# A change to a kernel

A Trainium2 kernel in raw Bass. Each change is traced through the code before it is run; then its result is given, and at the end why.

## The inputs

The reference program's inputs, by name, type and shape:

~~~text
L0_attn_x: float32 [2, 2048, 128]
L0_attn_w_dw: float32 [128, 3]
L0_attn_w_pw: float32 [128, 128]
L0_attn_w_qkv: float32 [384, 128]
L0_attn_w_o: float32 [128, 128]
L0_attn_w_gate: float32 [128, 128]
L0_attn_b_gate: float32 [128]
L0_attn_ln_g: float32 [128]
L0_attn_ln_b: float32 [128]
L0_attn_w_moe_gate: float32 [4, 128]
L0_attn_w1: float32 [4, 512, 128]
L0_attn_b1: float32 [4, 512]
L0_attn_w2: float32 [4, 128, 512]
L0_attn_b2: float32 [4, 128]
L0_ffn_router_w: float32 [16, 128]
L0_ffn_bias_gu: float32 [16, 512]
L0_ffn_bias_down: float32 [16, 128]
L0_ffn_blocks_gu: int32 [16, 512, 64]
L0_ffn_scales_gu: int32 [16, 512, 4]
L0_ffn_blocks_down: int32 [16, 128, 128]
L0_ffn_scales_down: int32 [16, 128, 8]
L1_attn_W_q: float32 [128, 128]
L1_ffn_Wqkv: float32 [6, 128, 3072]
L1_ffn_q_scale: float32 [6, 64]
L1_ffn_k_scale: float32 [6, 64]
L1_ffn_Wo: float32 [6, 1024, 128]
L1_ffn_ln_g: float32 [6, 128]
L1_ffn_ln_b: float32 [6, 128]
L1_ffn_W1: float32 [6, 128, 682]
L1_ffn_b1: float32 [6, 682]
L1_ffn_W2: float32 [6, 341, 128]
L1_ffn_b2: float32 [6, 128]
~~~

## The kernel

This version passes the check below. Parts that the changes do not touch are left out, as marked.

~~~python
from contextlib import ExitStack
import concourse.bass as bass
import numpy as np
from concourse import mybir
ALU = mybir.AluOpType
ACT = mybir.ActivationFunctionType
AX = mybir.AxisListType
F32 = mybir.dt.float32
F32R = mybir.dt.float32r
BF16 = mybir.dt.bfloat16
I32 = mybir.dt.int32
P = 128
# ... lines 13 to 20 left out
RSQRT_MAGIC = 0x5F3759DF
# ... lines 22 to 26 left out
    def sb(self, name, shape, dtype=F32):
        return self.ctx.enter_context(self.nc.sbuf_tensor(f"{self.tag}_{name}", list(shape), dtype))
    def bank(self, name, dtype=F32):
        return self.ctx.enter_context(self.nc.psum_tensor(f"{self.tag}_{name}_ps", [P, 512], dtype))
    def sem(self, name):
        semaphore = self.nc.alloc_semaphore(f"{self.tag}_{name}")
        self.taken.append(semaphore)
        return semaphore
# ... lines 35 to 37 left out
    nc.all_engine_barrier()
def upto(index, per=1, k=0):
    return index * per + (k + 1)
RSQRT_STEPS = 11
def rsqrt_step(nc, vec, i, x, y, t, magic, steps, done, waits_met):
    if i:
        vec.wait_ge(steps, done + i)
    if i == 0:
        nc.vector.tensor_scalar(y.bitcast(I32), x.bitcast(I32), 1, -1, ALU.logical_shift_right,
                                ALU.bitwise_xor).then_inc(steps, 1)
    elif i == 1:
        vec.sem_inc(waits_met)
        nc.vector.tensor_tensor(t.bitcast(I32), y.bitcast(I32), magic, ALU.add).then_inc(steps, 1)
    else:
        a, b = (t, y) if (i - 2) // 3 % 2 == 0 else (y, t)
        if (i - 2) % 3 == 0:
            nc.vector.tensor_tensor(b, a, a, ALU.mult).then_inc(steps, 1)
        elif (i - 2) % 3 == 1:
# ... lines 56 to 61 stand in the diff
def normalise_rows(nc, ctx, tag, x, xn, xT, ident, even_first=False, scale=None, bias=None):
    m = Memory(nc, ctx, tag)
    stats = m.sb("stats", [P, N_TILES, 6])
    mv = m.sb("mv", [P, N_TILES, 2])
    ve = m.sb("var_eps", [P, N_TILES])
    rstd = m.sb("rstd", [P, N_TILES])
    tmp = m.sb("tmp", [P, N_TILES])
    magic = m.sb("magic", [P, N_TILES], I32)
    banks = [m.bank(f"T{i}") for i in range(4)]
    magic_set, stat, steps, waits_met, rows_ready, T_ps, T_out = (
        m.sem(s) for s in ("magic_set", "stat", "steps", "waits_met", "rows_ready", "T_ps", "T_out"))
    with nc.Block() as block:
        @block.vector
        def _(v):
            nc.vector.memset(magic[:], RSQRT_MAGIC + 1).then_inc(magic_set, 1)
            for n in range(N_TILES):
                nc.vector.bn_stats(stats[:, n, :], x[:, n, :]).then_inc(stat, 1)
            v.wait_ge(stat, N_TILES)
# ... lines 80 to 82 left out
            nc.vector.tensor_scalar(ve[:], mv[:, :, 1], LN_EPS, None, ALU.add).then_inc(stat, 1)
            v.wait_ge(stat, 2 * N_TILES + 1)
            v.wait_ge(magic_set, 1)
            rsqrt_steps(nc, v, ve[:], rstd[:], tmp[:], magic[:], steps, 0, waits_met)
            v.wait_ge(steps, RSQRT_STEPS)
            for n in range(N_TILES):
                dst, src = xn[:, n, :], x[:, n, :]
                if even_first:
                    dst = dst.rearrange("p (two k) -> p k two", two=2)
                    src = src.rearrange("p (k two) -> p k two", two=2)
# ... lines 93 to 104 left out
        def _(act):
            for g in range(GROUPS):
                act.wait_ge(T_ps, g + 1)
                for t in range(G4):
                    src = banks[g % 4][:, t * P:(t + 1) * P]
                    if scale is None:
                        ins = nc.scalar.activation(xT(G4 * g + t), src, ACT.Copy)
                    else:
                        ins = nc.scalar.activation(xT(G4 * g + t), src, ACT.Identity, scale=scale, bias=bias)
                    ins.then_inc(T_out, 1)
def add_normalised(nc, ctx, tag, x, y):
# ... lines 116 to 121 left out
    magic = m.sb("magic", [P, N_TILES], I32)
    magic_set, stat, steps, waits_met, scaled, summed = (
        m.sem(s) for s in ("magic_set", "stat", "steps", "waits_met", "scaled", "summed"))
    with nc.Block() as block:
        @block.vector
        def _(v):
            nc.vector.memset(magic[:], RSQRT_MAGIC + 1).then_inc(magic_set, 1)
# ... lines 129 to 134 left out
            nc.vector.tensor_scalar(ve[:], mv[:, :, 1], LN_EPS, None, ALU.add).then_inc(stat, 1)
            v.wait_ge(stat, 2 * N_TILES + 1)
            v.wait_ge(magic_set, 1)
            rsqrt_steps(nc, v, ve[:], rstd[:], tmp[:], magic[:], steps, 0, waits_met)
            v.wait_ge(steps, RSQRT_STEPS)
# ... lines 140 to 142 left out
            for g in range(GROUPS):
# ... lines 144 to 147 left out
                nc.vector.tensor_tensor(x[:, sl, :], x[:, sl, :], y[:, sl, :], ALU.add).then_inc(summed, 1)
# ... lines 149 to 153 left out
class Fp4Decoder:
# ... lines 155 to 158 left out
    def __init__(self, nc, m, w, wgu, wdn):
        self.nc, self.w, self.wgu, self.wdn = nc, w, wgu, wdn
        cols = self.GU_COLS + self.DN_COLS
        self.blk = m.sb("fp4_blocks", [P, 2, cols], I32)
        self.scl = m.sb("fp4_scales", [P, 2, cols], I32)
        self.nib = m.sb("fp4_nibble", [P, self.GU_COLS], I32)
        self.cod = m.sb("fp4_code", [P, self.GU_COLS], I32)
        self.sgn = m.sb("fp4_sign", [P, self.GU_COLS], I32)
        self.sc = m.sb("fp4_signed_scale", [P, self.GU_COLS], I32)
        self.mag = m.sb("fp4_magnitude", [P, self.GU_COLS])
        self.in_dma = [m.sem("fp4_in_dma0"), m.sem("fp4_in_dma1")]
        self.step, self.decoded, self.waits_met = m.sem("fp4_step"), m.sem("fp4_decoded"), m.sem("fp4_waits_met")
    def load(self, sp, g, par):
        w, blk, scl, sem = self.w, self.blk, self.scl, self.in_dma[par]
# ... lines 173 to 203 left out
    def codes(self, v, g, before, par, nibbles, first, n):
        nc, step, base = self.nc, self.step, g * self.STEPS
# ... lines 206 to 209 left out
        before = before + len(nibbles)
# ... lines 211 to 218 left out
        nc.vector.tensor_scalar(mag, cod, 2.0, -8.0, ALU.mult, ALU.add).then_inc(step, 1)
    def values(self, v, g, before, n, dst):
        nc, step, base = self.nc, self.step, g * self.STEPS
# ... lines 222 to 224 left out
        nc.vector.scalar_tensor_tensor(mag, cod, -2.0, mag, ALU.add, ALU.max).then_inc(step, 1)
# ... lines 226 to 231 left out
def fp4_experts(nc, w, x, ident, wgu, wdn):
    with ExitStack() as ctx:
# ... lines 234 to 239 left out
        with ExitStack() as c1:
# ... lines 241 to 245 left out
            with ExitStack() as c2, nc.Block() as block:
# ... lines 247 to 308 left out
                def _(v):
# ... lines 310 to 317 left out
                    nc.vector.tensor_scalar(den[:], e2[:], 1.0, None, ALU.add).then_inc(step, 1)
# ... lines 319 to 333 left out
                    nc.vector.tensor_tensor(comb[:], comb[:], hot[:], ALU.add).then_inc(combined, 1)
# ... lines 335 to 339 left out
        with ExitStack() as c2, nc.Block() as block:
# ... lines 341 to 351 left out
            def _(pool):
                with pool.Fori(0, EXPERTS // 2) as i:
                    for par in range(2):
                        pool.wait_ge(up_ps, (i * 2 + par) * 16 + 16)
                        for q in range(4):
                            src = wgu[:, bass.ds(i * 2 + par, 1), (q // 2) * FE:(q // 2 + 1) * FE]
                            src = src.rearrange("p e (k two) -> p (e k) two", two=2)[:, :, q % 2]
# ... lines 359 to 392 left out
            def _(act):
                nc.scalar.nop().then_inc(silu_done, 2)
                with act.Fori(0, EXPERTS // 2) as i:
                    for par in range(2):
                        for g in range(GROUPS):
                            s = (i * 2 + par) * 8 + g
                            for c in range(2):
                                act.wait_ge(gate_ps, s * 2 + (c + 1))
                                act.wait_ge(h_ready, s * 2 + (c + 1))
                                nc.scalar.activation(sil[:, c, :], gate[c][:], ACT.Silu,
                                                     bias=bias_slot[par][:, c:c + 1]).then_inc(silu_done, 1)
            @block.vector
            def _(v):
# ... lines 406 to 408 left out
                def hidden(i, par, g, c):
# ... lines 410 to 413 left out
                    nc.vector.scalar_tensor_tensor(h[:, g % 2, c, :], up[c][:], bias_slot[par][:, 2 + c:3 + c],
                                                   sil[:, c, :], ALU.add, ALU.mult).then_inc(h_ready, 1)
                def combine(i, par, g):
                    s = (i * 2 + par) * 8 + g
                    v.wait_ge(down_ps, s + 3)
                    for t in range(G4):
                        n = G4 * g + t
                        ins = nc.vector.scalar_tensor_tensor(y[:, n, :], dn[g % 2][:, t * D:(t + 1) * D],
                                                             comb[:, n, bass.ds(i * 2 + par, 1)], y[:, n, :], ALU.mult, ALU.add)
# ... lines 423 to 439 left out
AC = AF // P
# ... lines 441 to 453 left out
def conv_attention_mixture(nc, w, x, ident, fp4_w, wgu, wdn):
    with ExitStack() as ctx:
        m = Memory(nc, ctx, "a")
        x1 = m.sb("x1", [P, N_TILES, D])
        with ExitStack() as c1:
# ... lines 459 to 475 left out
            with ExitStack() as c2, nc.Block() as block:
# ... lines 477 to 490 left out
                def _(v):
# ... lines 492 to 495 left out
                    with v.Fori(0, GROUPS // 2) as i:
                        for par in range(2):
# ... lines 498 to 501 left out
                            for k in (1, 2):
                                v.wait_ge(conv, g * 3 + k)
                                nc.vector.scalar_tensor_tensor(cv[:, par], src(k), wdw[:, k:k + 1], cv[:, par], ALU.mult, ALU.add
                                                               ).then_inc(conv, 1)
                            v.wait_ge(d_ps, g + 1)
                            nc.vector.tensor_tensor(x1T[:, :, bass.ds(g * (2 * P) + 1, 2 * P)],
                                                    db[par][:].rearrange("p (b t) -> p b t", b=B), src(2), ALU.add).then_inc(d_out, 1)
                            v.wait_ge(t_ps, g + 3)
                            rows = x1[:, bass.ds(g * G4, G4), :]
                            nc.vector.tensor_tensor(rows, tb[par][:].rearrange("p (t d) -> p t d", t=G4), rows, ALU.add).then_inc(t_out, 1)
# ... lines 512 to 526 left out
            with ExitStack() as c2, nc.Block() as block:
# ... lines 528 to 555 left out
                names = ("zeroed tile_ready delta_ready qkv_ps gate_ps tanh_done cos_done sin_done roped floored exped "
                         "phi_ready v_ready qkT_ps qT_ready qx_ready kx_ready s_ps masked num_ps upd_ps upd_masked "
                         "state_ready den_ready rden_ready at_ready aT_ps aT_ready o_ps gated x2_ready waits_met")
                (zeroed, tile_ready, delta_ready, qkv_ps, gate_ps, tanh_done, cos_done, sin_done, roped, floored, exped,
# ... lines 560 to 632 left out
                def _(act):
# ... lines 634 to 636 left out
                    def from_projection(u, b):
# ... lines 638 to 641 left out
                        nc.scalar.activation(th[:, b, :], vg_b[:, 0:D], ACT.Tanh, scale=0.5).then_inc(tanh_done, 1)
                        act.wait_ge(floored, u + 1)
# ... lines 644 to 662 left out
                def _(v):
# ... lines 664 to 670 left out
                    def phis(u, j, b):
# ... lines 672 to 676 left out
                        src4 = qk_b[:, 0:2 * D].rearrange("p (h d two) -> p h d two", d=AD // 2, two=2)
                        dst4 = rs[:, b, :].rearrange("p (h d two) -> p h d two", d=AD // 2, two=2)
                        for s in range(2):
                            tab = rope[:, 1, bass.ds(j, 1), :].rearrange("p j (d two) -> p j d two", two=2)[:, :, :, s]
# ... lines 681 to 683 left out
                        nc.vector.tensor_tensor(rc[:, b, :], rc[:, b, :], rs[:, b, :], ALU.add).then_inc(roped, 1)
                        v.wait_ge(roped, u + 1)
                        nc.vector.tensor_scalar(neg[:, b, :], rc[:, b, :], 0.0, None, ALU.min).then_inc(floored, 1)
                    def phis_end(u, b):
                        v.wait_ge(exped, u + 1)
                        nc.vector.scalar_tensor_tensor(phi[:, b, :], rc[:, b, :], 0.0, neg[:, b, :], ALU.max, ALU.add
# ... lines 690 to 692 left out
                    def tile(j, b, more=True):
# ... lines 694 to 707 left out
                        nc.vector.tensor_tensor(state[:, b, :], state[:, b, :], upd[:], ALU.add).then_inc(state_ready, 1)
                        v.wait_ge(num_ps, u + 1)
                        n3 = num_b[:, 0:W].rearrange("p (h c) -> p h c", c=VW)
                        nc.vector.tensor_scalar(den[:], n3[:, :, AD], 1e-6, None, ALU.add).then_inc(den_ready, 1)
# ... lines 712 to 720 left out
                        nc.vector.scalar_tensor_tensor(gt[:], th[:, b, :], 1.0, o_b[:, 0:D], ALU.add, ALU.mult).then_inc(gated, 1)
# ... lines 722 to 724 left out
                        nc.vector.scalar_tensor_tensor(row, gt[:], 0.5, row, ALU.mult, ALU.add).then_inc(x2_ready, 1)
# ... lines 726 to 730 left out
        with ExitStack() as c1:
# ... lines 732 to 739 left out
            with ExitStack() as c3:
# ... lines 741 to 755 left out
                with ExitStack() as c2:
                    normalise_rows(nc, c2, "ao", x1, h, lambda n: hT[:, n, :], ident, scale=gb[:, 0:1], bias=gb[:, 1:2])
                with ExitStack() as c2, nc.Block() as block:
# ... lines 759 to 804 left out
                    def _(v):
                        lb3 = lb[:, 0:N_TILES * AE].rearrange("p (n e) -> p n e", e=AE)
                        v.wait_ge(lg_ps, 1)
                        nc.vector.tensor_reduce(mx[:], lb3, AX.X, ALU.max).then_inc(step, 1)
# ... lines 809 to 819 left out
                        nc.vector.tensor_reduce(sm[:], gw[:], AX.X, ALU.add).then_inc(step, 1)
# ... lines 821 to 824 left out
                        for g in range(GROUPS):
                            v.wait_ge(y_ps, g + 1)
                            rows = x1[:, G4 * g:G4 * g + G4, :]
                            nc.vector.tensor_tensor(rows, yb[g % 2][:].rearrange("p (t d) -> p t d", t=G4), rows, ALU.add).then_inc(y_out, 1)
            with ExitStack() as c2, nc.Block() as block:
# ... lines 830 to 863 left out
                def _(act):
                    nc.scalar.nop().then_inc(hid_ready, 4)
                    with act.Fori(0, GROUPS) as g:
                        for e in range(AE):
                            act.wait_ge(dn_ps, g * AE + (e + 1))
                            for c in range(AC):
                                act.wait_ge(up_ps, g * (AE * AC) + (e * AC + c + 1))
                                nc.scalar.activation(hid[:, e % 2, c, :], up[c][:], ACT.Silu,
                                                     bias=b1[:, e * AC + c:e * AC + c + 1]).then_inc(hid_ready, 1)
                @block.vector
                def _(v):
# ... lines 875 to 877 left out
                    with v.Fori(0, GROUPS // 2) as i:
                        for par in range(2):
                            g = i * 2 + par
                            for e in range(AE):
                                v.wait_ge(dn_ps, g * AE + (e + 3))
                                v.wait_ge(added, g * AE + (e + 2))
                                for t in range(G4):
                                    row = x1[:, bass.ds(g * G4 + t, 1), :].rearrange("p n d -> p (n d)")
                                    wt = gw[:, bass.ds(g * G4 + t, 1), e]
                                    ins = nc.vector.scalar_tensor_tensor(row, dn[e % 2][:, t * D:(t + 1) * D], wt, row, ALU.mult, ALU.add)
# ... lines 888 to 952 left out
HEADS = 16
HD = 64
INNER = HEADS * HD
WINDOW = 32
PAIRS = HEADS // 2
# ... lines 958 to 961 left out
def rotary_constants():
    f = np.float32
    half = np.arange(0, HD, 2, dtype=f)
    inv_freq = (f(1.0) / f(10000.0) ** (half / f(HD))).astype(f)
# ... lines 966 to 968 left out
    base = ((half + f(0.4 * HD)) / f(1.4 * HD)).astype(f).astype(np.float64)
    power = ((np.arange(T) % P) - P // 2) / (WINDOW // 2)
    scale = base[None, :] ** power[:, None]
    two = lambda a: np.concatenate([a, a], -1)
    sign = np.concatenate([-np.ones(HD // 2), np.ones(HD // 2)])
    tabs = np.stack([two(cos * scale) * 8.0, two(sin * scale) * sign * 8.0,
                     two(cos / scale), two(sin / scale) * sign])
    tabs = tabs.reshape(4, J, P, HD).transpose(2, 0, 1, 3).astype(f)
    step = two((base ** (P / (WINDOW // 2)))[None, :])[0]
# ... lines 978 to 987 left out
def windowed_transformer(nc, w, x_outer, out):
    ctx = ExitStack()
    with ctx:
# ... lines 991 to 1002 left out
        tabs = m.sb("tables", [P, 4, (J + 1) * HD])
        qks = m.sb("qk_scale", [P, 4, HD])
        decay = m.sb("decay", [P, 1])
        mask = m.sb("mask", [P, 2, 2 * KEYS], BF16)
        ident = m.sb("ident", [P, P])
        identb = m.sb("identb", [P, P], BF16)
        magic = m.sb("magic", [P, 2 * HEADS], I32)
        kexp = [m.sb(f"k_expanded{b}", [P, PAIRS, 2, KEYS]) for b in range(B)]
        vals = [m.sb(f"v{b}", [P, 2, INNER]) for b in range(B)]
        act_t = m.sb("actT", [P, 2, 3, G4 * P])
        A = [m.bank("A0"), m.bank("A1")]
        T0, O0 = m.bank("T0"), m.bank("O0")
        S = [m.bank("S0"), m.bank("S1")]
        PT = [m.bank("PT0"), m.bank("PT1")]
        init = m.sem("init")
        waits_met = m.sem("waits_met")
        x_ln = m.sem("x_ln")
        xcur = m.sb("x_tile", [P, D])
        xh = m.sb("xT_hi", [P, P], F32R)
        xl = m.sb("xT_lo", [P, P], F32R)
# ... lines 1023 to 1029 stand in the diff
        nmax = m.sb("neg_max", [P, HEADS])
        nmx = m.sb("neg_max_scaled", [P, HEADS])
        pr = m.sb("probs", [P, 2, 2, KEYS])
        den = m.sb("den", [P, HEADS])
        rden = m.sb("inv_den", [P, HEADS])
        pT = m.sb("probsT", [P, 2, 2 * P])
        pTh = m.sb("probsT_before", [P, 2, 2 * WINDOW])
        o_n = m.sb("attn", [P, INNER])
        oT = m.sb("attnT", [P, PAIRS, P])
        fst = m.sb("ff_stats", [P, G4, 6])
        fmv = m.sb("ff_mv", [P, 2, G4, 2])
        fve = m.sb("ff_ve", [P, G4])
        frs = m.sb("ff_rstd", [P, 2, G4])
        frt = m.sb("ff_tmp", [P, G4])
        xn = m.sb("ff_xn", [P, G4, D])
        fx = m.sb("ff_xT", [P, G4 * P])
        fxh = m.sb("ff_xT_hi", [P, G4 * P], F32R)
        fxl = m.sb("ff_xT_lo", [P, G4 * P], F32R)
        gl = o_n[:].rearrange("p (c t) -> p c t", c=2)
        table_probe = m.sb("table_probe", [1, 1])
        probed = m.sem("probed")
        shift_main = m.sem("shift_main")
        shift_row = m.sem("shift_row")
        w_dma = m.sem("w_dma")
        wo_dma = m.sem("wo_dma")
        small_dma = m.sem("small_dma")
        tab_dma = m.sem("tab_dma")
        w_hi, w_lo = m.sem("w_hi"), m.sem("w_lo")
        tab_ready = m.sem("tab_ready")
        w1_hi, w1_lo = m.sem("w1_hi"), m.sem("w1_lo")
        x_tile_ready = m.sem("x_tile_ready")
        xT_ps = m.sem("xT_ps")
        xh_ready, xl_ready = m.sem("xh_ready"), m.sem("xl_ready")
        proj_ps, proj_copied, proj_squared = m.sem("proj_ps"), m.sem("proj_copied"), m.sem("proj_squared")
# ... lines 1064 to 1069 stand in the diff
        qk_T_ps = m.sem("qk_T_ps")
        q_T_ready = m.sem("q_T_ready")
        k_T_low, k_T_high = m.sem("k_T_low"), m.sem("k_T_high")
        k_before = m.sem("k_before")
        scores_ps, max_done, exp_done = m.sem("scores_ps"), m.sem("max_done"), m.sem("exp_done")
        pT_ps, pTh_ready = m.sem("pT_ps"), m.sem("pTh_ready")
        pT_first, pT_second = m.sem("pT_first"), m.sem("pT_second")
        pv_ps = m.sem("pv_ps")
        rden_ready, attn_ready = m.sem("rden_ready"), m.sem("attn_ready")
        aT_ps, aT_ready = m.sem("aT_ps"), m.sem("aT_ready")
        wo_ps, resid_a = m.sem("wo_ps"), m.sem("resid_a")
        f_stat, f_aggr, f_ve, f_newton = m.sem("f_stat"), m.sem("f_aggr"), m.sem("f_ve"), m.sem("f_newton")
        f_xn, f_xT_ps, f_xT, f_xh, f_xl = (m.sem(s) for s in ("f_xn", "f_xT_ps", "f_xT", "f_xh", "f_xl"))
        f_gate_ps, f_a_ps, f_gelu, f_act = (m.sem(s) for s in ("f_gate_ps", "f_a_ps", "f_gelu", "f_act"))
        f_out_ps, resid_f = m.sem("f_out_ps"), m.sem("resid_f")
        U = N_TILES
        MLP_LOADS = 3
        SHIFTS = J + GROUPS
        FRONTS = U + 1
        CHUNKS = (2, 3, 0, 1, 4, 5)
        XS = U + 2
        def prepare_attention(pool, l, ln):
            for c in range(3):
                pool.dma_start(wstage[:], w["Wqkv"][bass.ds(ln, 1), :, c * 1024:(c + 1) * 1024]
                               .rearrange("l p n -> p (l n)")).then_inc(w_dma, DMA)
                if c == 0:
                    pool.dma_start(wo[:], w["Wo"][bass.ds(ln, 1)].rearrange("l (c p) n -> p (l c) n", p=P)
                                   ).then_inc(wo_dma, DMA)
                    pool.dma_start(tabs[:, :, 0:J * HD], w["rotary"].rearrange("p a j d -> p a (j d)")).then_inc(tab_dma, DMA)
                    for a, name in enumerate(("q_scale", "q_swap", "k_scale", "k_swap")):
                        pool.dma_start(qks[:, a, :], w[name][bass.ds(ln, 1), :].broadcast_to([P, HD])
# ... lines 1101 to 1109 left out
            for a in range(4):
                t3 = tabs[:, a, 0:J * HD].rearrange("p (j d) -> p j d", d=HD)
                nc.gpsimd.tensor_tensor(t3, t3, qks[:, a, :].unsqueeze(1).broadcast_to([P, J, HD]), ALU.mult
                                        ).then_inc(tab_ready, 1)
        with ExitStack() as c2, nc.Block() as block:
# ... lines 1115 to 1117 left out
            mv = m2.sb("mv", [P, N_TILES, 2])
            ve = m2.sb("ve", [P, N_TILES])
            rstd = m2.sb("rstd", [P, N_TILES])
            tmp = m2.sb("tmp", [P, N_TILES])
            magic32 = m2.sb("magic32", [P, N_TILES], I32)
            loaded, zeroed, stat, steps, mbf = (m2.sem(s) for s in ("loaded", "zeroed", "stat", "steps", "mbf"))
            @block.sync
            def _(sp):
                sp.dma_start(maskf, w["mask"].rearrange("p v h k -> p v (h k)")).then_inc(loaded, DMA)
                sp.dma_start(ident[:], w["ident"]).then_inc(loaded, DMA)
                sp.dma_start(decay[:], w["decay"]).then_inc(loaded, DMA)
            @block.gpsimd
            def _(pool):
                for b in range(B):
                    nc.gpsimd.memset(kexp[b][:], 0.0).then_inc(init, 1)
                nc.gpsimd.memset(tabs[:, :, J * HD:(J + 1) * HD], 0.0).then_inc(init, 1)
                prepare_attention(pool, 0, 0)
            @block.vector
# ... lines 1136 to 1141 stand in the diff
                nc.vector.memset(magic32[:], RSQRT_MAGIC + 1).then_inc(zeroed, 1)
                for n in range(N_TILES):
                    nc.vector.bn_stats(stats[:, n, :], x_outer[:, n, :]).then_inc(stat, 1)
                v.wait_ge(stat, N_TILES)
                for n in range(N_TILES):
                    nc.vector.bn_aggr(mv[:, n, :], stats[:, n, :]).then_inc(stat, 1)
                v.wait_ge(stat, 2 * N_TILES)
                nc.vector.tensor_scalar(ve[:], mv[:, :, 1], LN_EPS, None, ALU.add).then_inc(stat, 1)
                v.wait_ge(stat, 2 * N_TILES + 1)
                v.wait_ge(zeroed, 3)
                rsqrt_steps(nc, v, ve[:], rstd[:], tmp[:], magic32[:], steps, 0, waits_met)
                v.wait_ge(steps, RSQRT_STEPS)
                for n in range(N_TILES):
                    for half, dst in ((0, xs[:, n // B, n % B, 0:64]), (1, xb[:, n // B, n % B, :])):
                        nc.vector.tensor_scalar(dst, x_outer[:, n, 64 * half:64 * half + 64], mv[:, n, 0:1],
                                                rstd[:, n:n + 1], ALU.subtract, ALU.mult).then_inc(x_ln, 1)
                v.wait_ge(loaded, 3 * DMA)
                nc.vector.tensor_copy(mask[:], maskf).then_inc(mbf, 1)
                nc.vector.tensor_copy(identb[:], ident[:]).then_inc(mbf, 1)
        with nc.Block() as block:
# ... lines 1162 to 1187 left out
            def _(pool):
# ... lines 1189 to 1198 left out
                def sin_terms(f, j, k):
                    pool.wait_ge(proj_copied, f * 6 + (l + (4 - 2 * k)))
                    pool.sem_inc(waits_met)
                    v4 = raw[:, k, :].rearrange("p (h s d) -> p h s d", h=HEADS, s=2)
                    o4 = sn[:, k, :].rearrange("p (h s d) -> p h s d", h=HEADS, s=2)
                    tab = tabs[:, 2 * k + 1, bass.ds(j * HD, HD)]
                    for s in range(2):
                        nc.gpsimd.tensor_tensor(o4[:, :, s, :], v4[:, :, 1 - s, :],
                                                tab[:, 32 * s:32 * s + 32].unsqueeze(1).broadcast_to([P, HEADS, 32]),
                                                ALU.mult).then_inc(sin_done, 1)
                def rotate(f, k):
                    pool.wait_ge(sin_done, (f * 2 + (1 - k)) * 2 + 2)
                    pool.wait_ge(k_cos_done if k else q_cos_done, f + 1)
                    nc.gpsimd.tensor_tensor(raw[:, k, :], sq[:, k, :], sn[:, k, :], ALU.add).then_inc(rotated, 1)
                def q_cos_terms(f, j):
                    pool.wait_ge(ssq_ready, f * 2 + 2)
                    pool.sem_inc(waits_met)
                    nc.gpsimd.tensor_tensor(sq[:, 0, :].rearrange("p (h d) -> p h d", d=HD),
                                            raw[:, 0, :].rearrange("p (h d) -> p h d", d=HD),
                                            tabs[:, 0, bass.ds(j * HD, HD)].unsqueeze(1).broadcast_to([P, HEADS, HD]),
                                            ALU.mult).then_inc(q_cos_done, 1)
                with pool.Fori(0, DEPTH) as l:
                    pool.wait_ge(shift_main, DMA * (l * SHIFTS + 1))
                    pool.wait_ge(shift_row, DMA * (l * SHIFTS + 1))
                    f0 = l * FRONTS
# ... lines 1224 to 1230 left out
                    sin_terms(f0, 0, 1)
                    sin_terms(f0, 0, 0)
                    q_cos_terms(f0, 0)
                    pool.wait_ge(rotated, f0 * 2 + 1)
                    rotate(f0, 0)
                    split_w1(l)
                    with pool.Fori(0, J // 2) as i:
                        for jj in range(2):
                            for b in range(B):
                                j = i * 2 + jj
                                u = j * 2 + b
                                f = f0 + (u + 1)
# ... lines 1243 to 1260 left out
            def _(pe):
# ... lines 1262 to 1323 left out
                def attend(a, p, b, jj):
# ... lines 1325 to 1329 left out
                    for h in range(2):
                        col = ((p % 4) * 2 + h) * HD
                        vcol = (2 * p + h) * HD
                        nc.tensor.matmul(bank[:, col:col + HD], pT[:, p % 2, h * P:(h + 1) * P],
                                         vals[b][:, jj, vcol:vcol + HD], start=True, stop=True)
                        last = nc.tensor.matmul(bank[0:WINDOW, col:col + HD],
                                                pTh[P - WINDOW:P, p % 2, h * WINDOW:(h + 1) * WINDOW],
                                                vals[b][P - WINDOW:P, 1 - jj, vcol:vcol + HD], start=False, stop=True,
# ... lines 1338 to 1351 left out
                with pe.Fori(0, DEPTH) as l:
                    f0 = l * FRONTS
# ... lines 1354 to 1357 left out
                    for c in range(6):
                        project(f0, c, l * XS)
                    pe.wait_ge(proj_copied, f0 * 6 + (l + 5))
                    transpose_x(l * XS + 1)
                    transpose_q0(f0)
                    transpose_q1(f0)
                    transpose_k0(f0)
                    transpose_k1(f0)
                    project(f0 + 1, 0, l * XS + 1)
                    for p in range(2):
                        scores(l * U, f0, p, 0, 0)
                    with pe.Fori(0, J // 2) as i:
                        for jj in range(2):
                            for b in range(B):
# ... lines 1372 to 1374 left out
                                f = f0 + (u + 1)
# ... lines 1376 to 1461 left out
            def _(act):
# ... lines 1463 to 1465 left out
                def drain(f, c):
                    act.wait_ge(proj_ps, f * 6 + (l + (c + 1)))
                    k, half = CHUNKS[c] // 2, c % 2
                    dst = raw[:, k, half * 512:half * 512 + 512]
                    nc.scalar.activation(dst, A[(c + 1) % 2][:], ACT.Copy).then_inc(proj_copied, 1)
                    nc.scalar.activation(sq[:, k, half * 512:half * 512 + 512], A[(c + 1) % 2][:], ACT.Square
                                         ).then_inc(proj_squared, 1)
                def drain_v(f, c, b, jj):
                    act.wait_ge(proj_ps, f * 6 + (l + (c + 1)))
                    nc.scalar.activation(vals[b][:, jj, (c - 4) * 512:(c - 3) * 512], A[(c + 1) % 2][:], ACT.Copy
                                         ).then_inc(proj_copied, 1)
                def drain_q_T(f, half):
                    act.wait_ge(qk_T_ps, f * 4 + (half + 1))
                    nc.scalar.activation(qT[:, 4 * half:4 * half + 4, :], (O0, PT[0])[half][:], ACT.Copy).then_inc(q_T_ready, 1)
                def drain_k_T(f, half, b):
                    act.wait_ge(k_before, f + (l + 1))
                    act.wait_ge(qk_T_ps, f * 4 + (half + 3))
# ... lines 1483 to 1488 stand in the diff
                        act.wait_ge(pT_ps, a * 8 + (p - 1))
                        act.wait_ge(pTh_ready, a * 8 + (p - 1))
                    for h in range(2):
                        head = slice(2 * p + h, 2 * p + h + 1)
                        nc.scalar.activation(pr[:, p % 2, h, :], S[p % 2][:, h * KEYS:(h + 1) * KEYS], ACT.Exp,
                                             scale=rn[:, b, 0, head], bias=nmx[:, head], accum_out=den[:, head]
                                             ).then_inc(exp_done, 1)
                def drain_probs(a, p):
                    act.wait_ge(pT_ps, a * 8 + (p + 1))
                    act.wait_ge(pv_ps, a * 8 + (p - 1))
                    nc.scalar.activation(pT[:, p % 2, :], PT[p % 2][:, 0:2 * P], ACT.Copy).then_inc(pT_second, 1)
                def attn_T(a, half):
                    act.wait_ge(aT_ps, a * 2 + (half + 1))
                    nc.scalar.activation(oT[:, 4 * half:4 * half + 4, :], A[1 - half][:], ACT.Copy).then_inc(aT_ready, 1)
                nc.scalar.nop().then_inc(aT_ready, 2)
                nc.scalar.nop().then_inc(k_T_low, 4)
                with act.Fori(0, DEPTH) as l:
                    f0 = l * FRONTS
                    split_x(l * XS)
                    for c in range(4):
# ... lines 1509 to 1514 stand in the diff
                    drain_k_T(f0, 0, 0)
                    drain_k_T(f0, 1, 0)
                    drain(f0 + 1, 0)
                    with act.Fori(0, J // 2) as i:
                        for jj in range(2):
                            for b in range(B):
                                u = (i * 2 + jj) * 2 + b
                                a = l * U + u
                                f = f0 + (u + 1)
                                exps(a, 0, b)
                                exps(a, 1, b)
                                drain(f, 1)
                                for p in range(PAIRS):
                                    if p >= 4:
                                        drain_probs(a, p)
                                    if p == 5:
                                        split_x(l * XS + (u + 2))
                                    if p + 2 < PAIRS:
                                        exps(a, p + 2, b)
                                    if p < 2:
# ... lines 1535 to 1540 stand in the diff
                                drain_q_T(f, 1)
                                attn_T(a, 1)
                                drain_k_T(f, 0, 1 - b)
                                drain_k_T(f, 1, 1 - b)
                                drain(f + 1, 0)
                    def split_group(mg):
                        act.wait_ge(f_xT_ps, mg + 1)
                        nc.scalar.activation(fx[:], T0[:], ACT.Identity, scale=vecs[:, 0:1], bias=vecs[:, 1:2]).then_inc(f_xT, 1)
                        act.wait_ge(f_xT, mg + 1)
                        nc.scalar.activation(fxh[:], fx[:], ACT.Copy).then_inc(f_xh, 1)
                    act.wait_ge(small_dma, (l + 1) * (MLP_LOADS * DMA))
                    m0 = l * (GROUPS + 1)
                    split_group(m0)
                    act.wait_ge(f_xh, m0 + 1)
                    nc.scalar.activation(table_probe[:], fx[0:1, 0:1], ACT.Gelu).then_inc(probed, 1)
                    with act.Fori(0, GROUPS) as g:
                        q = l * GROUPS + g
                        for c, (o, sz) in enumerate(FF_CHUNKS):
                            act.wait_ge(f_gate_ps, q * 3 + (c + 1))
                            if c == 0:
                                act.wait_ge(f_act, q * 3 + 3)
                            if c == 2:
                                act.wait_ge(f_act, q * 3 + 4)
                            nc.scalar.activation(gl[0:sz, c % 2, :], S[c % 2][0:sz, :], ACT.Gelu,
                                                 bias=vecs[0:sz, 5 + c:6 + c]).then_inc(f_gelu, 1)
                        act.wait_ge(f_a_ps, q * 3 + 3)
                        split_group(m0 + g + 1)
            @block.vector
            def _(v):
                def split_x_low(n):
                    v.wait_ge(xh_ready, n + 1)
# ... lines 1572 to 1578 stand in the diff
                    v.wait_ge(ssq_ready, f * 2 + 1)
                    nc.vector.tensor_tensor(sq[:, 1, :].rearrange("p (h d) -> p h d", d=HD),
# ... lines 1581 to 1595 stand in the diff
                    v.wait_ge(rotated, f * 2 + 1)
                    r3 = raw[:, 1, :].rearrange("p (h d) -> p h d", d=HD)
                    nc.vector.tensor_tensor(r3, r3, rn[:, b, 1, :].unsqueeze(2).broadcast_to([P, HEADS, HD]), ALU.mult
                                            ).then_inc(k_scaled, 1)
                def keys_before(f, b, since):
                    v.wait_ge(k_T_low, f * 2 + since)
                    v.wait_ge(k_T_high, f * 2 + since)
                    kview = kexp[b][:].rearrange("p c h k -> p (c h) k")
                    nc.vector.tensor_scalar(kview[:, :, 0:WINDOW], kview[:, :, P:KEYS], decay[:, 0:1], None,
                                            ALU.mult).then_inc(k_before, 1)
                def drain_k_T_high(f, half, b):
                    v.wait_ge(k_before, f + (l + 1))
                    v.wait_ge(qk_T_ps, f * 4 + (half + 3))
                    nc.vector.tensor_copy(kexp[b][64:128, 4 * half:4 * half + 4, 1, WINDOW:KEYS],
                                          (O0, PT[1])[half][64:128, :].rearrange("p (c t) -> p c t", c=4)
                                          ).then_inc(k_T_high, 1)
                def find_max(a, p):
                    v.wait_ge(scores_ps, a * 8 + (2 * l + (p + 1)))
                    nc.vector.tensor_reduce(nmax[:, 2 * p:2 * p + 2], S[p % 2][:, 0:2 * KEYS].rearrange("p (h k) -> p h k", h=2),
                                            AX.X, ALU.max, negate=True).then_inc(max_found, 1)
                def scale_max(a, p, b):
                    hs = slice(2 * p, 2 * p + 2)
                    v.wait_ge(max_found, a * 8 + (2 * l + (p + 1)))
                    nc.vector.tensor_tensor(nmx[:, hs], nmax[:, hs], rn[:, b, 0, hs], ALU.mult).then_inc(max_done, 1)
# ... lines 1620 to 1628 left out
                def normalise_attention(a, half):
# ... lines 1630 to 1634 left out
                    ins = nc.vector.tensor_tensor(o_n[:, half * 512:half * 512 + 512].rearrange("p (h d) -> p h d", d=HD),
                                                  (O0, T0)[half][:].rearrange("p (h d) -> p h d", d=HD),
                                                  rden[:, hs].unsqueeze(2).broadcast_to([P, 8, HD]), ALU.mult)
                    ins.then_inc(attn_ready, 1)
                    return ins
                def residual(a, j, b):
                    v.wait_ge(wo_ps, a + 1)
                    lo = xs[:, bass.ds(j, 1), b, 0:64].rearrange("p j d -> p (j d)")
                    hi = xb[:, bass.ds(j, 1), b, :].rearrange("p j d -> p (j d)")
                    nc.vector.tensor_tensor(lo, T0[:, 0:64], lo, ALU.add).then_inc(resid_a, 1)
                    nc.vector.tensor_tensor(hi, T0[:, 64:128], hi, ALU.add).then_inc(resid_a, 1)
                nc.vector.nop().then_inc(attn_ready, 2)
                nc.vector.nop().then_inc(resid_a, 2)
                nc.vector.nop().then_inc(k_T_high, 4)
                nc.vector.nop().then_inc(resid_f, 4)
                nc.vector.nop().then_inc(f_act, 3)
                with v.Fori(0, DEPTH) as l:
                    f0 = l * FRONTS
                    v.wait_ge(tab_ready, (l + 1) * 4)
                    split_x_low(l * XS)
                    sum_squares(f0, 1)
                    k_cos_terms(f0, 0)
                    sum_squares(f0, 0)
# ... lines 1658 to 1664 stand in the diff
                    keys_before(f0 + 1, 1, 2)
                    split_x_low(l * XS + 1)
                    drain_k_T_high(f0, 0, 0)
                    drain_k_T_high(f0, 1, 0)
                    for p in range(2):
                        find_max(l * U, p)
                        scale_max(l * U, p, 0)
                    with v.Fori(0, J // 2) as i:
                        for jj in range(2):
                            for b in range(B):
                                j = i * 2 + jj
                                u = j * 2 + b
# ... lines 1677 to 1683 stand in the diff
                                    if p < 4:
                                        drain_probs(a, p)
                                    if step is not None:
                                        newton_step(f, 1 - b, step + 1)
                                    if p + 2 < PAIRS:
                                        find_max(a, p + 2)
                                    if step is not None:
                                        newton_step(f, 1 - b, step + 2)
                                    if p + 2 < PAIRS:
                                        scale_max(a, p + 2, b)
                                    if p == 0:
                                        sum_squares(f, 1)
                                    if p == 1:
                                        k_cos_terms(f, j + b)
                                    if p == 2:
# ... lines 1699 to 1706 stand in the diff
                                        scale_k(f, 1 - b)
                                normalise_attention(a, 1)
                                keys_before(f + 1, b, 2)
                                for half in range(2):
                                    drain_k_T_high(f, half, 1 - b)
                                for p in range(2):
                                    find_max(a + 1, p)
                                    scale_max(a + 1, p, 1 - b)
                                residual(a, j, b)
                    def rows_of(g):
                        return xs[:, bass.ds(g * 2, 2), :, :].rearrange("p j b d -> p (j b) d")
                    def group_stats(g, ms):
                        xg = rows_of(g)
                        for t in range(G4):
                            nc.vector.bn_stats(fst[:, t, :], xg[:, t, :]).then_inc(f_stat, 1)
                    def group_variance(ms, gp):
                        v.wait_ge(f_stat, ms * 4 + 4)
                        v.sem_inc(waits_met)
# ... lines 1725 to 1727 left out
                        nc.vector.tensor_scalar(fve[:], fmv[:, gp, :, 1], LN_EPS, None, ALU.add).then_inc(f_ve, 1)
                    def group_rstd(ms, gp, i):
                        if i == 0:
                            v.wait_ge(f_ve, ms + 1)
                        rsqrt_step(nc, v, i, fve[:], frs[:, gp, :], frt[:], magic[:, 0:G4], f_newton, ms * RSQRT_STEPS, waits_met)
                    def group_normalise(g, ms, gp):
                        v.wait_ge(f_newton, ms * RSQRT_STEPS + RSQRT_STEPS)
# ... lines 1735 to 1741 left out
                    def gate(q, gp, c):
# ... lines 1743 to 1745 left out
                        nc.vector.scalar_tensor_tensor(act_t[0:sz, gp, c, :], PT[c % 2][0:sz, :], vecs[0:sz, 2 + c:3 + c],
                                                       gl[0:sz, c % 2, :], ALU.add, ALU.mult).then_inc(f_act, 1)
# ... lines 1748 to 1751 left out
                    for gp in range(2):
                        group_stats(gp, s0 + gp)
                        group_variance(s0 + gp, gp)
                        for i in range(6 if gp else RSQRT_STEPS):
# ... lines 1756 to 1759 left out
                    def group(g, gp, residual=True):
# ... lines 1761 to 1767 left out
                        for i in range(8, RSQRT_STEPS):
# ... lines 1769 to 1778 left out
                    def add_outputs(g, gp, half):
# ... lines 1780 to 1783 left out
                        nc.vector.tensor_tensor(rows, o3[:, :, 64 * half:64 * half + 64], rows, ALU.add).then_inc(resid_f, 1)
# ... lines 1785 to 1794 left out
                    for i in range(6, RSQRT_STEPS):
                        group_rstd(s0 + (GROUPS + 1), 1, i)
        with ExitStack() as c2, nc.Block() as block:
# ... lines 1798 to 1803 left out
            magic32 = m2.sb("magic32", [P, N_TILES], I32)
# ... lines 1805 to 1807 left out
            def _(v):
                nc.vector.memset(magic32[:], RSQRT_MAGIC + 1).then_inc(zeroed, 1)
# ... lines 1810 to 1816 left out
                nc.vector.tensor_scalar(ve[:], mv[:, :, 1], LN_EPS, None, ALU.add).then_inc(stat, 1)
# ... lines 1818 to 1820 left out
                v.wait_ge(steps, RSQRT_STEPS)
# ... lines 1822 to 1827 left out
                for b in range(B):
                    for q in range(4):
                        js = slice(q * J // 4, (q + 1) * J // 4)
                        nc.vector.tensor_tensor(xo[:, js, b, 0:64], xo[:, js, b, 0:64], xs[:, js, b, 0:64], ALU.add
                                                ).then_inc(summed, 1)
                        nc.vector.tensor_tensor(xo[:, js, b, 64:D], xo[:, js, b, 64:D], xb[:, js, b, :], ALU.add
# ... lines 1834 to 1886 left out
def windowed_layout(a):
# ... lines 1888 to 1895 left out
    swap = lambda s: np.concatenate([s[:, HD // 2:], s[:, :HD // 2]], 1)
# ... lines 1897 to 1922 left out
~~~

## The check

Each version is built for the chip and then run in the instruction-level simulator with its race detector on. The run must end, and the outputs must be finite and agree with the reference within bounds. A version can fail by a data race, a semaphore race, a deadlock, NaN or inf, wrong values, a read of memory that it has not written, or a refusal by the build. The simulator fills memory that was never written with NaN and refuses most reads of bytes that still belong to an earlier tile.

## Change 1, to the kernel above

~~~diff
--- before.py
+++ after.py
@@ -56,6 +56,8 @@
             nc.vector.scalar_tensor_tensor(b, b, -0.5, x, ALU.mult, ALU.mult).then_inc(steps, 1)
         else:
             nc.vector.scalar_tensor_tensor(b, b, 1.5, a, ALU.add, ALU.mult).then_inc(steps, 1)
+def rsqrt_guess(nc, x, y, offset):
+    return nc.scalar.activation(y.bitcast(I32), x.bitcast(I32), ACT.Identity, scale=-0.5, bias=offset)
 def rsqrt_steps(nc, vec, x, y, t, magic, steps, done, waits_met):
     for i in range(RSQRT_STEPS):
         rsqrt_step(nc, vec, i, x, y, t, magic, steps, done, waits_met)
@@ -1023,7 +1025,9 @@
         raw = m.sb("qk", [P, 2, INNER])
         sq = m.sb("squares", [P, 2, INNER])
         sn = m.sb("sin_terms", [P, 2, INNER])
-        ssq = m.sb("sum_squares", [P, 2, HEADS])
+        ssq = m.sb("sum_squares", [P, 2, HEADS, 2])
+        floored = m.sb("sums_floored", [P, 2 * HEADS])
+        guess_offset = m.sb("guess_offset", [P, 1])
         rn = m.sb("inv_norm", [P, 2, 2, HEADS])
         rt = m.sb("newton_tmp", [P, 2 * HEADS])
         qT = m.sb("qT", [P, PAIRS, P])
@@ -1064,6 +1068,7 @@
         ssq_ready = m.sem("ssq_ready")
         ssq_floor = m.sem("ssq_floor")
         newton = m.sem("newton")
+        floor_set = m.sem("floor_set")
         k_cos_done, q_cos_done, sin_done, rotated = (m.sem(s) for s in ("k_cos_done", "q_cos_done", "sin_done", "rotated"))
         k_scaled = m.sem("k_scaled")
         max_found = m.sem("max_found")
@@ -1136,6 +1141,8 @@
             def _(v):
                 nc.vector.memset(xs[:].rearrange("p j b d -> p (j b d)"), 0.0).then_inc(zeroed, 1)
                 nc.vector.memset(magic[:], RSQRT_MAGIC + 1).then_inc(zeroed, 1)
+                nc.vector.memset(ssq[:, :, :, 1], 1e-24).then_inc(floor_set, 1)
+                nc.vector.memset(guess_offset[:], float(RSQRT_MAGIC)).then_inc(floor_set, 1)
                 for b in range(B):
                     nc.vector.memset(vals[b][:], 0.0).then_inc(init, 1)
                 nc.vector.memset(act_t[64:P, :, 2, :], 1.0).then_inc(init, 1)
@@ -1483,6 +1490,11 @@
                     nc.scalar.activation(kexp[b][0:64, 4 * half:4 * half + 4, 0, WINDOW:KEYS],
                                          (O0, PT[1])[half][0:64, :].rearrange("p (c t) -> p c t", c=4), ACT.Copy
                                          ).then_inc(k_T_low, 1)
+                def guess(f):
+                    act.wait_ge(floor_set, 2)
+                    act.wait_ge(ssq_floor, f + 1)
+                    act.wait_ge(newton, f * RSQRT_STEPS)
+                    rsqrt_guess(nc, floored[:], rt[:], guess_offset[:, 0:1]).then_inc(newton, 2)
                 def exps(a, p, b):
                     act.wait_ge(max_done, a * 8 + (2 * l + (p + 1)))
                     if p >= 2:
@@ -1509,6 +1521,7 @@
                         drain(f0, c)
                     drain_v(f0, 4, 0, 0)
                     drain_v(f0, 5, 0, 0)
+                    guess(f0)
                     split_x(l * XS + 1)
                     drain_q_T(f0, 0)
                     drain_q_T(f0, 1)
@@ -1535,6 +1548,8 @@
                                         drain(f, p + 2)
                                     if p in (2, 3):
                                         drain_v(f, p + 2, 1 - b, (jj + b) % 2)
+                                    if p == 3:
+                                        guess(f)
                                     if p == 7:
                                         attn_T(a, 0)
                                 drain_q_T(f, 0)
@@ -1572,7 +1587,7 @@
                     nc.vector.tensor_tensor(xl[:], A[1][:, 0:P], xh[:].bitcast(F32), ALU.subtract).then_inc(xl_ready, 1)
                 def sum_squares(f, k):
                     v.wait_ge(proj_squared, f * 4 + (l + (4 - 2 * k)))
-                    nc.vector.tensor_reduce(ssq[:, k, :], sq[:, k, :].rearrange("p (h d) -> p h d", d=HD), AX.X, ALU.add
+                    nc.vector.tensor_reduce(ssq[:, k, :, 0], sq[:, k, :].rearrange("p (h d) -> p h d", d=HD), AX.X, ALU.add
                                             ).then_inc(ssq_ready, 1)
                 def k_cos_terms(f, j):
                     v.wait_ge(proj_copied, f * 6 + (l + 2))
@@ -1581,15 +1596,12 @@
                                             raw[:, 1, :].rearrange("p (h d) -> p h d", d=HD),
                                             tabs[:, 2, bass.ds(j * HD, HD)].unsqueeze(1).broadcast_to([P, HEADS, HD]),
                                             ALU.mult).then_inc(k_cos_done, 1)
+                def floor_sums(f):
+                    v.wait_ge(ssq_ready, f * 2 + 2)
+                    nc.vector.tensor_reduce(floored[:], ssq[:].rearrange("p k h two -> p (k h) two"), AX.X, ALU.max
+                                            ).then_inc(ssq_floor, 1)
                 def newton_step(f, b, i):
-                    sums = ssq[:].rearrange("p k h -> p (k h)")
-                    if i == 0:
-                        v.wait_ge(ssq_ready, f * 2 + 2)
-                        nc.vector.tensor_scalar(sums, sums, 1e-24, None, ALU.max).then_inc(ssq_floor, 1)
-                        return
-                    if i == 1:
-                        v.wait_ge(ssq_floor, f + 1)
-                    rsqrt_step(nc, v, i - 1, sums, rn[:, b, :, :].rearrange("p k h -> p (k h)"), rt[:], magic[:], newton,
+                    rsqrt_step(nc, v, i, floored[:], rn[:, b, :, :].rearrange("p k h -> p (k h)"), rt[:], None, newton,
                                f * RSQRT_STEPS, waits_met)
                 def scale_k(f, b):
                     v.wait_ge(newton, f * RSQRT_STEPS + RSQRT_STEPS)
@@ -1658,7 +1670,8 @@
                     v.wait_ge(sin_done, f0 * 4 + 2)
                     v.wait_ge(k_cos_done, f0 + 1)
                     nc.vector.tensor_tensor(raw[:, 1, :], sq[:, 1, :], sn[:, 1, :], ALU.add).then_inc(rotated, 1)
-                    for i in range(12):
+                    floor_sums(f0)
+                    for i in range(2, RSQRT_STEPS):
                         newton_step(f0, 0, i)
                     scale_k(f0, 0)
                     keys_before(f0, 0, 4)
@@ -1677,7 +1690,9 @@
                                 a = l * U + u
                                 f = f0 + (u + 1)
                                 for p in range(PAIRS):
-                                    step = 4 * (p - 3) if 3 <= p < 6 else None
+                                    step = 2 + 3 * (p - 4) if 4 <= p < 7 else None
+                                    if p == 3:
+                                        floor_sums(f)
                                     drain_probs_before(a, p)
                                     if step is not None:
                                         newton_step(f, 1 - b, step)
@@ -1699,8 +1714,6 @@
                                         sum_squares(f, 0)
                                     if p == 5:
                                         split_x_low(l * XS + (u + 2))
-                                    if step is not None:
-                                        newton_step(f, 1 - b, step + 3)
                                     if p == 5:
                                         normalise_attention(a, 0)
                                     if p == 7:
~~~

### Trace

1. The diff, hunk by hunk.
 - `rsqrt_guess`: new ScalarE `Identity` on int32 views, scale -0.5, bias from a [P,1] tile.
 - `ssq` grows to [P,2,16,2]; new `floored` [P,32] and `guess_offset` [P,1].
 - New semaphore `floor_set`.
 - Two VectorE memsets in the first block, on `ssq[..., 1]` and `guess_offset`.
 - ScalarE `guess(f)`: three waits, writes `rt`, adds 2 to `newton`.
 - `guess(f0)` after `drain_v(f0, 5, 0, 0)`; `guess(f)` at p == 3 in the loop.
 - `sum_squares` writes `ssq[:, k, :, 0]`.
 - `floor_sums` is new; `newton_step` loses steps 0 and 1 and the in-place floor.
 - VectorE prologue: `floor_sums(f0)`, then steps 2 to 10.
 - VectorE loop: `floor_sums(f)` at p == 3, three steps at each of p = 4, 5, 6; the fourth call per p is removed.

2. Does the guess land in the operand that step 2 reads? For i = 2, `(i - 2) // 3 % 2 == 0` gives a = t, b = y, so step 2 computes y = t*t with t = `rt`. The guess writes `rt`. Steps 5 to 7 end in t, and steps 8 to 10 end in y = `rn[:, b]`. The old step 1 also wrote t. `magic` is passed as None, and only i = 1 uses it, which is no longer reached.

3. Is the guess's value right? The old pair gave magic - (x >> 1). The new form reads x's bits as an integer, converts it to fp32, multiplies by -0.5 and adds 0x5F3759DF (about 1.597e9). For x = 1e-24 the bits are about 3.96e8, giving about 1.40e9; for x = 1 they are about 1.065e9, giving about 1.065e9. Both are positive and below 2^31. An fp32 near 1e9 is rounded to 64 or 128 units, about 1e-5 of a mantissa, far below the guess's own error of a few percent. The same three Newton rounds follow. The Trainium skill's ScalarE page gives func(scale*in + bias) computed in fp32, with the bias allowed as a [128,1] pointer; `guess_offset` is an fp32 [P,1]. Values agree.

4. Does the `newton` count still add up? Per f: 2 from the guess, then steps 2 to 10 add nine, total 11 = `RSQRT_STEPS`. At f = 0 the guess waits for 0, raises it to 2; step 2 waits 0 + 2, step 3 waits 3, step 10 waits 10 and leaves 11. `scale_k` waits 11. At f = 1 the guess waits 11 and leaves 13, and step 2 waits 13. Within a layer f runs f0 to f0 + U, which is `FRONTS` values, so the next layer starts at exactly `FRONTS * 11`. The loop's steps: p = 4 runs 2, 3, 4; p = 5 runs 5, 6, 7; p = 6 runs 8, 9, 10. `scale_k` comes under p == 7, after them.

5. Two engines now raise `newton`. Can a wait be met by the wrong increment? `guess(f + 1)` needs `ssq_floor` at f + 2, which VectorE raises only in a `floor_sums` issued after `scale_k(f)`'s wait has passed. So ScalarE's +2 is ordered after every VectorE wait of the preceding f. Inside one f each wait value has a single reaching increment. No ambiguity.

6. Races on `floored` and `rt`. `floor_sums(f)` overwrites `floored`; its earlier readers are guess(f-1), which step 2's wait covers, and steps 3, 6, 9 of f-1. Step 10's wait on 10 covers step 9. The guess overwrites `rt`, last read by step 10, and `act.wait_ge(newton, f * RSQRT_STEPS)` covers that completion. Step 3 reads `floored`, written by `floor_sums` on its own engine: the guess waited `ssq_floor`, and step 2 waited on the guess, so the order holds transitively.

7. Races on `ssq`. `sum_squares(f+1, 1)` at the next tile's p = 0 overwrites what `floor_sums(f)` read; the same chain through `ssq_floor`, guess and step 2 covers it. `floor_sums` waits `ssq_ready` for f * 2 + 2, and the two sums are issued at p = 0 and p = 2, before p = 3.

8. Who writes the floor column before the first read? The memset on `ssq[:, :, :, 1]` does, and the sums write only column 0, so it survives. ScalarE waits `floor_set` 2, but `floor_sums` has no wait on it. Is that a VectorE write-then-read without order? The memset is in the first block, `floor_sums` in the next. On VectorE in between stands `v.wait_ge(zeroed, 3)`, met only by the `magic32` memset, which is issued later on the same queue; the Trainium skill calls VectorE's queue strict FIFO, which is not by itself a completion promise. Further evidence: `mbf`, raised by the copies into `mask` and `identb`, is waited on by no line of its block and belongs to that block's memory, so what the next block reads of `mask` is likely ordered by the block's end. The block ends where its `with` is left, before the next `with nc.Block() as block:`. Many waited VectorE instructions (`stat`, `steps`) also lie between. The suspicion is small but stays as residual.

9. Deadlock in the loop. ScalarE at p = 3 issues `exps(a, 5)`, `drain_v(f, 5, ...)`, then the guess. `exps(a, 5)` waits `max_done` from VectorE's `scale_max` at p = 3, which follows `floor_sums` there, so `ssq_floor` is already raised or in flight. `floor_sums` needs `sum_squares(f, 0)`, hence chunk 3's square, drained at ScalarE p = 1. VectorE at p = 4 then blocks in step 2 until ScalarE finishes p = 3. Does ScalarE's p = 3 need anything from VectorE's p = 4 after that point? `exps(a, 5)` needs `pTh_ready` of pair 3, issued at p = 3. Chunk 5's projection comes from TensorE, whose loop order is not shown; what VectorE p = 4 makes after step 2 is the maximum of pair 6, used only by `exps(a, 6)` at ScalarE p = 4, itself behind chunk 5's drain. So no cycle.

10. Deadlock in the prologue. The guess follows six drains. `floor_sums(f0)` follows `sin_done` and `k_cos_done`; the Pool terms need only `proj_copied` from those drains. VectorE's `split_x_low(l * XS + 1)` comes after the Newton steps, and ScalarE's `split_x(l * XS + 1)` comes after the guess, so neither is needed earlier.

11. `rn[:, 1 - b]` is first written at p = 4 instead of p = 3: later in VectorE order, so earlier readers keep at least the old ordering. The end moves from p = 5 to p = 6, still before `scale_k`.

12. Legality: `floor_sums` reduces [P,32,2] over X to [P,32], fp32 in SBUF. Growth is 128 + 128 + 4 bytes plus padding and one semaphore. An increment of 2 on a compute instruction is new in form; `nop` already uses 2 and 4.

13. Weighing: no count, order or value fails on the printed lines. The riskiest new access is ScalarE's write of `rt`, closed by `act.wait_ge(newton, f * RSQRT_STEPS)`. Residual doubt sits on the unwaited floor column and the int32 activation. A pass is forecast.

Verdict before the run: it passes the check (chance of passing: 82 in 100).

### Result

The version passed the check. It also gave the right result on a Trainium2 chip.

## Why change 1 passed

A near version read memory that it had not written, or went out of bounds:

~~~text
RuntimeError: Attempt to read data for sbuf tensor d_newton_tmp (id: 177) accessed memory that's potentially conflicting with
  - ax_hidden (line 28, 
~~~

From that version to this one:

~~~diff
--- before.py
+++ after.py
@@ -1491,9 +1491,9 @@
                                          (O0, PT[1])[half][0:64, :].rearrange("p (c t) -> p c t", c=4), ACT.Copy
                                          ).then_inc(k_T_low, 1)
-                def guess(f, b):
+                def guess(f):
                     act.wait_ge(floor_set, 2)
                     act.wait_ge(ssq_floor, f + 1)
                     act.wait_ge(newton, f * RSQRT_STEPS)
-                    rsqrt_guess(nc, floored[:], rn[:, b, :, :].rearrange("p k h -> p (k h)"), guess_offset[:, 0:1]).then_inc(newton, 2)
+                    rsqrt_guess(nc, floored[:], rt[:], guess_offset[:, 0:1]).then_inc(newton, 2)
                 def exps(a, p, b):
                     act.wait_ge(max_done, a * 8 + (2 * l + (p + 1)))
@@ -1522,5 +1522,5 @@
                     drain_v(f0, 4, 0, 0)
                     drain_v(f0, 5, 0, 0)
-                    guess(f0, 0)
+                    guess(f0)
                     split_x(l * XS + 1)
                     drain_q_T(f0, 0)
@@ -1550,5 +1550,5 @@
                                         drain_v(f, p + 2, 1 - b, (jj + b) % 2)
                                     if p == 3:
-                                        guess(f, 1 - b)
+                                        guess(f)
                                     if p == 7:
                                         attn_T(a, 0)
~~~

The place that could most easily break is the hand-over from ScalarE's guess to VectorE's first Newton step. For i = 2 the line `a, b = (t, y) if (i - 2) // 3 % 2 == 0 else (y, t)` gives a = t, which is `rt`, named `newton_tmp`. Step 2 runs `nc.vector.tensor_tensor(b, a, a, ALU.mult)`, so it reads `rt` before any VectorE step has written it; step 5 is the first that does. Before the change, `nc.vector.tensor_tensor(t.bitcast(I32), y.bitcast(I32), magic, ALU.add)` wrote `rt`, and `newton_step` no longer reaches that step. The new line `rsqrt_guess(nc, floored[:], rt[:], guess_offset[:, 0:1]).then_inc(newton, 2)` takes its place, and step 2's wait for `done + 2` orders it.

The near version wrote the guess into `rn[:, b, :, :]`. Its message reports a read of `d_newton_tmp` conflicting with `ax_hidden`, an earlier tensor. The reading instruction is not named; in the printed lines the first read of `rt` is step 2 in the prologue. Step 2 would then also have overwritten the guess in `rn`.

The deciding rule comes from the check and the message: most reads of bytes that still belong to an earlier tile are refused, as the near version's was. The counts come from the code: 2 + 9 = 11 = `RSQRT_STEPS`.

The trace in hindsight. The forecast was right. Step 2 decided it, by finding that step 2 reads t = `rt` and that the guess writes `rt`; steps 4 to 6 supply the counts and the order.

One wording is false. Step 8 says the wait on `zeroed` for 3 is "met only by the `magic32` memset"; `zeroed` gets one each from the memsets of `xs`, `magic` and `magic32`, and 3 needs all three.

Step 8 rested on the block's end, and step 9 on TensorE's unprinted loop order. The passing run settles, for the simulator, the floor column, the absence of a deadlock and the increment of 2. The right result on the chip supports the int32 `Identity` guess there.

To carry over. When the first step of an alternating two-buffer iteration moves to another engine, work out by index which buffer the first remaining step reads, and check that the moved write goes to that buffer and raises the count that step waits for.
